# A change to a kernel

A Trainium2 kernel in Tile for eight cores. Each change is traced through the code before it is run; then its result is given, and at the end why.

## The reference

~~~python
import numpy as np
import jax
import jax.numpy as jnp
def _softmax(x, axis=-1):
    return jax.nn.softmax(x, axis=axis)
def _gelu(x):
    return jax.nn.gelu(x, approximate=True)
def _silu(x):
    return jax.nn.silu(x)
def _sigmoid(x):
    return jax.nn.sigmoid(x)
def _layernorm(x, axis=-1, eps=1e-05):
    m = jnp.mean(x, axis=axis, keepdims=True)
    v = jnp.var(x, axis=axis, keepdims=True)
    return (x - m) / jnp.sqrt(v + eps)
def _scatter_add(tgt, idx, src, axis=0):
    return tgt.at[idx].add(src)
def _segment_sum(src, seg, n):
    return jax.ops.segment_sum(src, seg, n)
kernel_name = 'mk_seq_preln_d1_jaxref_r4_848234'
def setup_float32(seed: int=0):
    np.random.seed(seed)
    _w = jnp.asarray
    def _L0_attn_setup():
        import jax, jax.numpy as jnp
        import numpy as np
        N_EMBD = 256
        N_HEAD = 16
        HEAD_DIM = N_EMBD // N_HEAD
        LATENT_DIM = N_EMBD // 2
        B, T = (4, 512)
        key = jax.random.key(0)
        ks = jax.random.split(key, 5)
        def init(k, fan_in, fan_out):
            bound = 1.0 / np.sqrt(fan_in)
            return jax.random.uniform(k, (fan_in, fan_out), jnp.float32, -bound, bound)
        return {'x': jax.random.normal(ks[0], (B, T, N_EMBD), jnp.float32), 'Wc_down': init(ks[1], N_EMBD, LATENT_DIM), 'Wq_up': init(ks[2], LATENT_DIM, N_EMBD), 'Wkv_up': init(ks[3], LATENT_DIM, 2 * HEAD_DIM), 'Wc_proj': init(ks[4], N_EMBD, N_EMBD)}
    _L0_attn_in = _L0_attn_setup()
    def _L0_ffn_setup():
        import jax, jax.numpy as jnp
        import numpy as np
        B, S, N_EMBD = (4, 1024, 256)
        HIDDEN = 4 * N_EMBD
        M_BITS_FC = 3
        M_BITS_PROJ = 3
        BLOCK_K = 32
        def block_quant(v, m_bits, bk):
            *lead, K = v.shape
            vb = v.reshape(*lead, K // bk, bk)
            amax = jnp.max(jnp.abs(vb), axis=-1, keepdims=True)
            tiny = jnp.asarray(2.0 ** (-126), v.dtype)
            e = jnp.floor(jnp.log2(jnp.maximum(amax, tiny)))
            scale = jnp.exp2(e - m_bits)
            q = jnp.round(vb / scale) * scale
            q = vb + jax.lax.stop_gradient(q - vb)
            return q.reshape(v.shape)
        def lowprec_linear(x, w, b, m_bits, bk):
            xq = block_quant(x, m_bits, bk)
            wq = block_quant(w, m_bits, bk)
            return jnp.einsum('bsk,nk->bsn', xq, wq) + b
        key = jax.random.key(0)
        k0, k1, k2 = jax.random.split(key, 3)
        x = jax.random.normal(k0, (B, S, N_EMBD), jnp.float32)
        w_fc = jax.random.normal(k1, (HIDDEN, N_EMBD), jnp.float32) * (1.0 / np.sqrt(N_EMBD))
        b_fc = jnp.zeros((HIDDEN,), jnp.float32)
        w_proj = jax.random.normal(k2, (N_EMBD, HIDDEN), jnp.float32) * (1.0 / np.sqrt(HIDDEN))
        b_proj = jnp.zeros((N_EMBD,), jnp.float32)
        return {'x': x, 'w_fc': w_fc, 'b_fc': b_fc, 'w_proj': w_proj, 'b_proj': b_proj}
    _L0_ffn_in = _L0_ffn_setup()
    _d = {'L0_attn_x': _L0_attn_in['x'], 'L0_attn_Wc_down': _L0_attn_in['Wc_down'], 'L0_attn_Wq_up': _L0_attn_in['Wq_up'], 'L0_attn_Wkv_up': _L0_attn_in['Wkv_up'], 'L0_attn_Wc_proj': _L0_attn_in['Wc_proj'], 'L0_ffn_w_fc': _L0_ffn_in['w_fc'], 'L0_ffn_b_fc': _L0_ffn_in['b_fc'], 'L0_ffn_w_proj': _L0_ffn_in['w_proj'], 'L0_ffn_b_proj': _L0_ffn_in['b_proj']}
    _x0 = _d['L0_attn_x']
    _d['L0_attn_x'] = jax.random.normal(jax.random.fold_in(jax.random.key(0), 1), (8, 1024, 256), dtype=_x0.dtype)
    del _x0
    return _d
def reference_float32(L0_attn_x, L0_attn_Wc_down, L0_attn_Wq_up, L0_attn_Wkv_up, L0_attn_Wc_proj, L0_ffn_w_fc, L0_ffn_b_fc, L0_ffn_w_proj, L0_ffn_b_proj):
    def _L0_attn_ref(x, Wc_down, Wq_up, Wkv_up, Wc_proj):
        import jax, jax.numpy as jnp
        import numpy as np
        N_EMBD = 256
        N_HEAD = 16
        HEAD_DIM = N_EMBD // N_HEAD
        LATENT_DIM = N_EMBD // 2
        B, T = (4, 512)
        Bsz, Tlen, C = x.shape
        latent = x @ Wc_down
        q = (latent @ Wq_up).reshape(Bsz, Tlen, N_HEAD, HEAD_DIM)
        kv = latent @ Wkv_up
        k, v = (kv[..., :HEAD_DIM], kv[..., HEAD_DIM:])
        scale = 1.0 / np.sqrt(HEAD_DIM)
        att = jnp.einsum('bthd,bsd->bhts', q, k) * scale
        causal = jnp.tril(jnp.ones((Tlen, Tlen), dtype=bool))
        att = jnp.where(causal[None, None], att, -jnp.inf)
        att = jax.nn.softmax(att, axis=-1)
        y = jnp.einsum('bhts,bsd->bthd', att, v).reshape(Bsz, Tlen, C)
        return y @ Wc_proj
    def _L0_ffn_ref(x, w_fc, b_fc, w_proj, b_proj):
        import jax, jax.numpy as jnp
        import numpy as np
        B, S, N_EMBD = (4, 1024, 256)
        HIDDEN = 4 * N_EMBD
        M_BITS_FC = 3
        M_BITS_PROJ = 3
        BLOCK_K = 32
        def block_quant(v, m_bits, bk):
            *lead, K = v.shape
            vb = v.reshape(*lead, K // bk, bk)
            amax = jnp.max(jnp.abs(vb), axis=-1, keepdims=True)
            tiny = jnp.asarray(2.0 ** (-126), v.dtype)
            e = jnp.floor(jnp.log2(jnp.maximum(amax, tiny)))
            scale = jnp.exp2(e - m_bits)
            q = jnp.round(vb / scale) * scale
            q = vb + jax.lax.stop_gradient(q - vb)
            return q.reshape(v.shape)
        def lowprec_linear(x, w, b, m_bits, bk):
            xq = block_quant(x, m_bits, bk)
            wq = block_quant(w, m_bits, bk)
            return jnp.einsum('bsk,nk->bsn', xq, wq) + b
        h = lowprec_linear(x, w_fc, b_fc, M_BITS_FC, BLOCK_K)
        h = jax.nn.gelu(h, approximate=False)
        return lowprec_linear(h, w_proj, b_proj, M_BITS_PROJ, BLOCK_K)
    x = L0_attn_x
    x = x + _L0_attn_ref(_layernorm(x, axis=-1), L0_attn_Wc_down, L0_attn_Wq_up, L0_attn_Wkv_up, L0_attn_Wc_proj)
    x = x + _L0_ffn_ref(_layernorm(x, axis=-1), L0_ffn_w_fc, L0_ffn_b_fc, L0_ffn_w_proj, L0_ffn_b_proj)
    return x
_drawn_inputs = setup_float32
def setup_float32(seed=0):
    import zlib
    import numpy as np
    out = dict(_drawn_inputs(seed))
    spreads = {'L0_ffn_b_fc': (0.0, 0.1), 'L0_ffn_b_proj': (0.0, 0.1)}
    factors = {}
    for name, (base, spread) in spreads.items():
        noise = np.random.default_rng([zlib.crc32(name.encode()), seed]).standard_normal(out[name].shape)
        drawn = base * np.exp(spread * noise) if base else spread * noise
        out[name] = jnp.asarray(drawn.astype(out[name].dtype))
    for name, factor in factors.items():
        out[name] = (out[name] * factor).astype(out[name].dtype)
    return out
def setup_inputs():
    return {k: jnp.asarray(v).astype(jnp.bfloat16) for k, v in setup_float32(0).items()}
def reference(**inputs):
    out = reference_float32(**{k: v.astype(jnp.float32) for k, v in inputs.items()})
    return jax.tree.map(lambda v: v.astype(jnp.bfloat16), out)
~~~

## The kernel

This version passes the check below.

~~~python
from concourse import mybir
from concourse.kernels.custom_comms.mesh import tile_mesh_allgather_device
from concourse.masks import make_identity
F32 = mybir.dt.float32
BF = mybir.dt.bfloat16
I32 = mybir.dt.int32
ACT = mybir.ActivationFunctionType
ALU = mybir.AluOpType
AX = mybir.AxisListType
ENG = mybir.EngineType
T = 1024
C = 256
NT = 8
H = 16
HID = 1024
LAST = NT - 1
SAFE = 2.0 ** 64
START = 3500
FULL, LEAST = 2800, 3300
GELU_AT = (6, 12, 6)
def input_shard_spec():
    ax = ("core_a", "core_b", "hbm")
    return {"L0_attn_x": (ax, None, None), "L0_ffn_w_fc": (ax, None), "L0_ffn_w_proj": (None, ax)}
class Order:
    LAT = {"PE": 200, "V": 150, "S": 170, "G": 110, "D": 0, "Q": 1350}
    SAME = {"PE": 0, "V": 127, "S": 120, "G": 100, "D": 0, "Q": 1350}
    def __init__(self, caps):
        self.ops, self.caps, self.pe, self.idle = [], caps, {}, None
    def op(self, eng, cost, fn, deps=(), alloc=None, free=(), cols=0, pad=False):
        if eng == "PE":
            self.pe[len(self.ops)] = (cols, pad)
        self.ops.append((eng, cost, fn, [d for d in deps if d is not None], tuple((alloc or "").split()), tuple(free)))
        return len(self.ops) - 1
    def run(self):
        n = len(self.ops)
        succ = [[] for _ in range(n)]
        for k, o in enumerate(self.ops):
            for d in o[3]:
                succ[d].append(k)
        path = [0] * n
        for k in range(n - 1, -1, -1):
            o = self.ops[k]
            best = 0
            for s in succ[k]:
                lat = self.SAME[o[0]] if self.ops[s][0] == o[0] else self.LAT[o[0]]
                best = max(best, lat + path[s])
            path[k] = best + o[1]
        left = [len(o[3]) for o in self.ops]
        ready = [0] * n
        free_at = {}
        pool = dict(self.caps)
        releases = []
        waiting = {k for k in range(n) if left[k] == 0}
        order, t = [], 0
        fill, stream = {}, []
        while waiting:
            for r in [r for r in releases if r[0] <= t]:
                releases.remove(r)
                pool[r[1]] += 1
            done = False
            for k in sorted(waiting, key=lambda k: -path[k]):
                eng, cost, fn, deps, alloc, free = self.ops[k]
                if ready[k] > t or (eng != "D" and free_at.get(eng, 0) > t):
                    continue
                if any(pool[a] < alloc.count(a) for a in alloc):
                    continue
                if eng == "V" and any(self.ops[q][0] == eng and t < ready[q] < t + cost and path[q] > path[k] + 500
                       and t + cost - ready[q] > ready[q] - t and all(pool[a] for a in self.ops[q][4]) for q in waiting):
                    continue
                for a in alloc:
                    pool[a] -= 1
                if eng == "PE":
                    gap = t - free_at.get("PE", START)
                    fill[k] = 0 if not self.idle else int(0.7 * gap / (0.83 if t < 4000 else 0.5)) // 64 * 64
                    if self.idle and self.pe[k][1]:
                        seen = sum(c for s, c in stream if s > t - 2600)
                        fill[k] = max(0, min(512, LEAST - seen)) // 64 * 64
                        cost += fill[k] // 2
                    stream.append((t, self.pe[k][0] + min(fill[k], 512)))
                end = t + cost
                if eng != "D":
                    free_at[eng] = end
                for f in free:
                    releases.append((end + (0 if eng == "PE" else self.LAT[eng]), f))
                for s in succ[k]:
                    lat = self.SAME[eng] if self.ops[s][0] == eng else self.LAT[eng]
                    ready[s] = max(ready[s], end + lat)
                    left[s] -= 1
                    if left[s] == 0:
                        waiting.add(s)
                waiting.remove(k)
                order.append(k)
                done = True
                break
            if not done:
                gap = min([ready[k] for k in waiting if ready[k] > t] + [f for f in free_at.values() if f > t] + [r[0] for r in releases if r[0] > t]) - t
                seen = sum(c for s, c in stream if s > t - 2600)
                rate = 0.83 if t < 4500 else 0.51
                if self.idle and START < t and free_at.get("PE", 0) <= t and gap > 80 and (seen < FULL or t < 4500) and pool["m"] > 0:
                    c = min(512, max(64, int((0.8 if t > 4500 else 1) * gap / rate) // 64 * 64))
                    stream.append((t, c))
                    free_at["PE"] = t + c * rate
                    order.append(-c)
                    pool["m"] -= 1
                    releases.append((t + c * rate, "m"))
                    continue
                nxt = [ready[k] for k in waiting] + list(free_at.values()) + [r[0] for r in releases]
                t = min(x for x in nxt if x > t)
        self.span = max(free_at.values())
        for k in order:
            if k < 0:
                self.idle(-k)
            elif self.ops[k][2]:
                self.fill = fill.get(k, 0)
                self.ops[k][2]()
def kernel(tc, ins, outs):
    nc = tc.nc
    V, S, G, PE = nc.vector, nc.scalar, nc.gpsimd, nc.tensor
    x = ins["L0_attn_x"][0]
    wc, wq, wkv, wp = (ins["L0_attn_" + n] for n in ("Wc_down", "Wq_up", "Wkv_up", "Wc_proj"))
    wfc, bfc, wpr, bpr = (ins["L0_ffn_" + n] for n in ("w_fc", "b_fc", "w_proj", "b_proj"))
    out = outs[0]
    with (
        tc.sbuf_pool(name="const", bufs=1) as cst,
        tc.sbuf_pool(name="work", bufs=NT) as wk,
        tc.sbuf_pool(name="prob", bufs=12) as pp,
        tc.psum_pool(name="big", bufs=2) as psb,
        tc.psum_pool(name="avp", bufs=1) as psa,
        tc.psum_pool(name="misc", bufs=3) as psm,
    ):
        x_sb = cst.tile([128, NT, C], BF, name="x_sb")
        xr = x.rearrange("(i p) c -> p i c", p=128)
        nc.sync.dma_start(out=x_sb[:, 0:1], in_=xr[:, 0:1])
        wc_sb = cst.tile([128, 2, 128], BF, name="wc_sb")
        nc.scalar.dma_start(out=wc_sb[:], in_=wc[:, :].rearrange("(k p) l -> p k l", p=128))
        wq_sb = cst.tile([128, 256], BF, name="wq_sb")
        nc.scalar.dma_start(out=wq_sb[:], in_=wq[:, :])
        wkv_sb = cst.tile([128, 32], BF, name="wkv_sb")
        nc.sync.dma_start(out=wkv_sb[:], in_=wkv[:, :])
        nc.sync.dma_start(out=x_sb[:, 1:4], in_=xr[:, 1:4])
        nc.sync.dma_start(out=x_sb[:, 4:8], in_=xr[:, 4:8])
        ws_sb = cst.tile([128, 512], BF, name="ws_sb")
        nc.sync.dma_start(out=ws_sb[:, 0:256], in_=wfc[:, :])
        nc.sync.dma_start(out=ws_sb[:, 256:512].rearrange("p (n k) -> p n k", n=2), in_=wpr[:, :].rearrange("(n p) k -> p n k", p=128))
        wp_sb = cst.tile([128, 2, 256], BF, name="wp_sb")
        nc.sync.dma_start(out=wp_sb[:], in_=wp[:, :].rearrange("(k p) c -> p k c", p=128))
        bfc_sb = cst.tile([33, 512], BF, name="bfc_sb")
        G.memset(bfc_sb[:], 0.0)
        bpr_sb = cst.tile([128, C], BF, name="bpr_sb")
        nc.sync.dma_start(out=bfc_sb[0:1], in_=bfc[0:512].unsqueeze(0))
        nc.sync.dma_start(out=bfc_sb[32:33], in_=bfc[512:1024].unsqueeze(0))
        nc.sync.dma_start(out=bpr_sb[:], in_=bpr[:].unsqueeze(0).to_broadcast([128, C]))
        warm = cst.tile([128, 512], BF, name="warm")
        V.memset(warm[:], 0.0)
        idn = cst.tile([128, 128], BF, name="idn")
        make_identity(nc, idn[:])
        wq_pad = cst.tile([128, 16, 32], BF, name="wq_pad")
        V.memset(wq_pad[:], 0.0)
        wk_pad = cst.tile([128, 4, 32], BF, name="wk_pad")
        V.memset(wk_pad[:], 0.0)
        ones = cst.tile([33, 128], BF, name="ones")
        V.memset(ones[:], 1.0)
        prm = cst.tile([128, 32, 4], BF, name="prm")
        bfc_p = cst.tile([33, 4, 32, 4], BF, name="bfc_p")
        one_col = cst.tile([128, 1], BF, name="one_col")
        V.memset(one_col[:], 1.0)
        mhalf = cst.tile([128, 2], F32, name="mhalf")
        G.memset(mhalf[:], -0.5)
        qT = cst.tile([128, NT, 4, 128], BF, name="qT")
        kT = cst.tile([128, NT, 128], BF, name="kT")
        kz = cst.tile([128, NT, 4, 128], BF, name="kz")
        V.memset(kz[:], 0.0)
        v_ext = cst.tile([128, NT, 17], BF, name="v_ext")
        V.memset(v_ext[:, :, 16:17], 1.0)
        latT = cst.tile([128, NT, 128], BF, name="latT")
        rcs = cst.tile([128, NT, H], F32, name="rcs")
        st1 = cst.tile([128, NT, 6], F32, name="st1")
        mv1 = cst.tile([128, NT, 2], F32, name="mv1")
        rs1 = cst.tile([128, NT], F32, name="rs1")
        mv2 = cst.tile([128, NT, 2], F32, name="mv2")
        rs2 = cst.tile([128, NT], F32, name="rs2")
        flags = cst.tile([128, 8], BF, name="flags")
        obuf = cst.tile([128, NT, C], BF, name="obuf")
        every = cst.tile([128, 8, NT, C], BF, name="every")
        wsh = cst.tile([128, 512], BF, name="wsh")
        wall = cst.tile([128, 8, 512], BF, name="wall")
        caps = {"b": 2, "m": 3, "av": 1, "p": 12, "z": 3, "h": 3}
        cur = [Order(caps)]
        def op(*a, **k):
            return cur[0].op(*a, **k)
        class Box:
            pass
        def keep_warm(ps, most=1024):
            n = min(cur[0].fill, most)
            while n >= 64:
                w = min(n, 512)
                PE.matmul(ps[:, 0:w], lhsT=warm[:, 0:128], rhs=warm[:, 0:w], start=True, stop=True)
                n -= w
        def idle(n):
            t = psm.tile([128, 512], F32, name="m")
            PE.matmul(t[:, 0:n], lhsT=warm[:, 0:128], rhs=warm[:, 0:n], start=True, stop=True)
        cur[0].idle = idle
        def bank(most=512):
            t = psm.tile([128, 512], F32, name="m")
            keep_warm(t[:], most)
            return t[:]
        def rstd(r, var, n, dep):
            b = Box()
            def add():
                b.ve = wk.tile([128, n], F32, name="ve", padded_shape=[128, 2])
                G.tensor_scalar(b.ve[:], var, 1e-5, None, op0=ALU.add)
            k = op("G", 180, add, dep)
            return op("G", 350 + 165 * n, lambda: G.tensor_tensor(out=r, in0=b.ve[:], in1=mhalf[:, 0:n], op=ALU.pow), [k])
        def magic(b, n, dep):
            def expo():
                b.e = wk.tile([128, n], I32, name=f"e{n}")
                V.tensor_scalar(b.e[:], b.am.bitcast(I32), 0x7F800000, None, op0=ALU.bitwise_and)
            def scale():
                b.cm = wk.tile([128, n], BF, name=f"cm{n}")
                V.tensor_scalar(b.cm[:], b.e[:].bitcast(F32), 2.0 ** -126, 24.0, op0=ALU.max, op1=ALU.mult)
            return op("V", 80, scale, [op("V", 80, expo, dep)])
        def perm(t):
            return t.rearrange("p (h k b) -> p h k b", k=32, b=4)
        def nat(t):
            return t.rearrange("p (h b k) -> p h k b", b=4, k=32)
        def wide(cm, nh):
            return cm.rearrange("p (h b) -> p h b", b=4).unsqueeze(2).to_broadcast([128, nh, 32, 4])
        din = {0: op("D", 2050, None), 1: op("D", 3900, None), 4: op("D", 5500, None), "wc": op("D", 2600, None),
               "wq": op("D", 3300, None), "ws": op("D", 6500, None), "c": op("D", 8500, None)}
        kq, kk, kv, kd, qps = {}, {}, {}, {}, {}
        pads = {}
        def qkv(i0, n):
            b = Box()
            src = din[0 if i0 == 0 else 1 if i0 < 4 else 4]
            ag = []
            for i in range(i0, i0 + n):
                s = op("V", 335, lambda i=i: V.bn_stats(out=st1[:, i], in_=x_sb[:, i]), [src])
                ag.append(op("V", 75, lambda i=i: V.bn_aggr(out=mv1[:, i], in_=st1[:, i]), [s]))
            if i0 == 0:
                pads["q"] = op("V", 135, lambda: V.tensor_copy(wq_pad[:, :, 0:16], wq_sb[:].rearrange("p (h d) -> p h d", d=16)), [din["wq"]])
                pads["k"] = op("V", 85, lambda: V.tensor_copy(wk_pad[:, :, 0:16], wkv_sb[:, 0:16].unsqueeze(1).to_broadcast([128, 4, 16])), [din["wq"]])
            r = rstd(rs1[:, i0:i0 + n], mv1[:, i0:i0 + n, 1], n, ag)
            tr = []
            def norm(i):
                if i == i0:
                    b.xn = wk.tile([128, n, C], BF, name="xn", padded_shape=[128, 2, C], bufs=4)
                V.tensor_scalar(b.xn[:, i - i0], x_sb[:, i], mv1[:, i, 0:1], rs1[:, i:i + 1], op0=ALU.subtract, op1=ALU.mult)
            def transpose():
                b.tp = bank(4096).bitcast(BF)[:, 0:256 * n].rearrange("p (k n t) -> p k n t", k=2, n=n)
                for i in range(n):
                    for k in range(2):
                        PE.transpose(b.tp[:, k, i], b.xn[:, i, k * 128:(k + 1) * 128], idn[:])
            def xnT():
                b.xnT = wk.tile([128, 2, n, 128], BF, name="xnT", padded_shape=[128, 2, 2, 128], bufs=4)
                V.tensor_copy(b.xnT[:], b.tp[:])
            def lat():
                b.lp = bank()[:, 0:128 * n].rearrange("p (n t) -> p n t", n=n)
                for k in range(2):
                    PE.matmul(b.lp[:].rearrange("p n t -> p (n t)"), lhsT=wc_sb[:, k], rhs=b.xnT[:, k].rearrange("p n t -> p (n t)"), start=(k == 0), stop=(k == 1))
            def kvp():
                b.kp = bank()
                PE.matmul(b.kp[:, 0:n * 128], lhsT=wk_pad[:].rearrange("p g d -> p (g d)"), rhs=latT[:, i0:i0 + n].rearrange("p n t -> p (n t)"), start=True, stop=True, skip_group_check=True)
                for i in range(i0, i0 + n):
                    PE.matmul(b.kp[:, 256 + 16 * (i - i0):272 + 16 * (i - i0)], lhsT=latT[:, i], rhs=wkv_sb[:, 16:32], start=False, stop=True, skip_group_check=True)
            prev = r
            for i in range(i0, i0 + n):
                prev = op("V", 256, lambda i=i: norm(i), [prev])
            t1 = op("PE", 80 + 130 * n, transpose, [prev], alloc="m", cols=256 * n)
            t2 = op("V", 70 + 130 * n, xnT, [t1], free=["m"])
            l1 = op("PE", 80 + 130 * n, lat, [t2, din["wc"]], alloc="m", cols=256 * n)
            l2 = op("V", 70 + 135 * n, lambda: V.tensor_copy(latT[:, i0:i0 + n], b.lp[:]), [l1], free=["m"])
            p1 = op("PE", 100 + 80 * n, kvp, [l2, pads["k"]], alloc="m", cols=144 * n)
            k1 = op("V", 70 + 135 * n, lambda: V.tensor_copy(kT[:, i0:i0 + n], b.kp[:, 0:n * 128].rearrange("p (n t) -> p n t", n=n)), [p1])
            k2 = op("V", 85, lambda: V.tensor_copy(v_ext[:, i0:i0 + n, 0:16], b.kp[:, 256:256 + 16 * n].rearrange("p (n d) -> p n d", d=16)), [k1], free=["m"])
            def spread():
                for g in range(4):
                    r = slice(32 * g, 32 * g + 32)
                    nc.sync.dma_start(out=kz[r, i0:i0 + n, g], in_=kT[r, i0:i0 + n])
            dk = op("D", 2300, spread, [k1])
            for i in range(i0, i0 + n):
                def qp(i=i):
                    qps[i] = bank().rearrange("p (a t) -> p a t", a=4)
                    for a in range(4):
                        PE.matmul(qps[i][:, a], lhsT=wq_pad[:, 4 * a:4 * a + 4].rearrange("p g d -> p (g d)"), rhs=latT[:, i], start=True, stop=True)
                q1 = op("PE", 340, qp, [l2, pads["q"]] + ([k1] if i > i0 else []), alloc="m", cols=512)
                if i <= 2:
                    q2 = op("S", 480, lambda i=i: S.copy(qT[:, i], qps[i][:]), [q1], free=["m"])
                else:
                    q2 = op("V", 600, lambda i=i: V.tensor_copy(qT[:, i], qps[i][:]), [q1], free=["m"])
                kq[i], kk[i], kv[i], kd[i] = q2, k1, k2, dk
        def weights(cc):
            b = Box()
            def amax():
                am = wk.tile([128, 16], F32, name="wam", bufs=1)
                b.am = am[:]
                V.tensor_reduce(am[:], ws_sb[:].rearrange("p (b k) -> p b k", k=32), axis=AX.X, op=ALU.max, apply_absolute_value=True)
            def quant():
                b.z = wk.tile([128, 512], BF, name="wz", bufs=1)
                G.tensor_tensor(out=perm(b.z[:]), in0=nat(ws_sb[:]), in1=wide(b.cm[:], 4), op=ALU.add)
            def transpose():
                b.ps = bank().bitcast(BF)[:, 0:512].rearrange("p (k t) -> p k t", k=4)
                for k in range(4):
                    PE.transpose(b.ps[:, k], b.z[:, k * 128:(k + 1) * 128], prm[:].rearrange("p k b -> p (k b)") if k < 2 else idn[:])
            def send():
                cc.remote_dma_broadcast_einops(wall[:], wsh[:], remote_sem=cc.sems[8], repeat="R p f -> S p R f")
                cc.wait_inc(cc.sems[8], 16, acquire=[wall[:]])
            p = op("V", 140, lambda: V.tensor_copy(prm[:], idn[:].rearrange("p (b k) -> p k b", b=4)), [din[4]])
            m = magic(b, 16, [op("V", 600, amax, [din["ws"]])])
            z = op("G", 1050, quant, [m])
            z = op("V", 340, lambda: V.tensor_tensor(out=perm(b.z[:]), in0=perm(b.z[:]), in1=wide(b.cm[:], 4), op=ALU.subtract), [z])
            t1 = op("PE", 340, transpose, [z, p], alloc="m", cols=512)
            t2 = op("V", 340, lambda: V.tensor_copy(wsh[:], b.ps[:].rearrange("p k n -> p (k n)")), [t1], free=["m"])
            s = op("G", 100, send, [t2])
            bb = op("G", 1020, lambda: G.tensor_copy(bfc_p[:], bfc_sb[:].rearrange("p (h b k) -> p h k b", b=4, k=32)), [din["c"], s])
            return [op("D", 5000, None, [s]), bb]
        ps, pr, avs, act_prev = {}, {}, {}, [None]
        def scores(i, j, half):
            tiled = i < 2
            def f():
                sp = psb.tile([128, 2, 512], F32, name="sp", tag="b")
                keep_warm(sp[:, 0])
                for gb in range(2):
                    g = 2 * half + gb
                    if tiled:
                        PE.matmul(sp[:, gb], lhsT=kT[32 * g:32 * g + 32, j], rhs=qT[32 * g:32 * g + 32, i], start=True, stop=True,
                                  tile_position=(32 * g, 0))
                    else:
                        PE.matmul(sp[:, gb], lhsT=kz[:, j, g], rhs=qT[:, i].rearrange("p a t -> p (a t)"), start=True, stop=True)
                ps[i, j, half] = sp
            if tiled:
                return op("PE", 380, f, [kk[j], kq[i]], alloc="b", cols=256, pad=True)
            return op("PE", 430, f, [kd[j], kq[i]], alloc="b", cols=1024)
        def expo(i, j, half, dep):
            def f():
                p = pp.tile([128, 2, 4, 128], BF, name="p")
                S.activation(p[:].rearrange("p g a t -> p (g a t)"), ps.pop((i, j, half))[:].rearrange("p g n -> p (g n)"), ACT.Exp, scale=0.25)
                pr[i, j, half] = p
            def sel():
                pf = pr[i, j, half][:].rearrange("p g a t -> p (g a) t")
                G.affine_select(out=pf, in_=pf, pattern=[[0, 8], [1, 128]], compare_op=ALU.is_ge, fill=0.0, base=0, channel_multiplier=-1)
            k = op("S", 925, f, [dep, act_prev[0]], alloc="p", free=["b"])
            act_prev[0] = k
            return op("G", 1040, sel, [k]) if i == j else k
        def attend(i, j, half, deps, first, last):
            def f():
                if first:
                    avs[i] = psa.tile([128, H, 17], F32, name="av")
                for gb in range(2):
                    for a in range(4):
                        PE.matmul(avs[i][:, 4 * a + 2 * half + gb], lhsT=pr[i, j, half][:, gb, a], rhs=v_ext[:, j],
                                  start=(first and gb == 0 and a == 0), stop=last, skip_group_check=True)
            return op("PE", 280, f, deps + [kv[j]], alloc="av" if first else None, free=["p"], cols=136)
        x1bs, xqTs, kx = {}, {}, {}
        def mid(i, dep, y0=None):
            b = Box()
            fast = i >= LAST - 1
            def y():
                b.y = wk.tile([128, H, 16], BF, name="y", bufs=3)
                V.tensor_tensor(out=b.y[:], in0=avs[i][:, :, 0:16], in1=rcs[:, i].unsqueeze(2).to_broadcast([128, H, 16]), op=ALU.mult)
            def flip():
                yf = b.y[:].rearrange("p h d -> p (h d)")
                b.tp = bank().bitcast(BF)[:, 0:256].rearrange("p (k t) -> p k t", k=2)
                for k in range(2):
                    PE.transpose(b.tp[:, k], yf[:, k * 128:(k + 1) * 128], idn[:])
            def yT():
                b.yT = wk.tile([128, 2, 128], BF, name="yT", bufs=3)
                V.tensor_copy(b.yT[:], b.tp[:])
            def proj():
                b.op = bank()[:, 0:C]
                for k in range(2):
                    PE.matmul(b.op[:], lhsT=b.yT[:, k], rhs=wp_sb[:, k], start=(k == 0), stop=(k == 1))
            def x1():
                b.x1 = wk.tile([128, C], F32, name="x1", bufs=3)
                V.tensor_tensor(out=b.x1[:], in0=b.op[:], in1=x_sb[:, i], op=ALU.add)
            def x1b():
                x1bs[i] = wk.tile([128, C], F32, name="x1b")
                G.tensor_tensor(out=x1bs[i][:], in0=b.x1[:], in1=bpr_sb[:], op=ALU.add)
            def stats():
                b.st = wk.tile([128, 6], F32, name="st2", bufs=3)
                V.bn_stats(out=b.st[:], in_=b.x1[:])
            b.mv, b.r = mv2[:, i], rs2[:, i:i + 1]
            def xc():
                b.xc = wk.tile([128, C], F32, name="xc", bufs=3)
                if fast:
                    V.tensor_scalar(b.xc[:], b.x1[:], b.mv[:, 0:1], None, op0=ALU.subtract)
                else:
                    V.tensor_scalar(b.xc[:], b.x1[:], b.mv[:, 0:1], b.r, op0=ALU.subtract, op1=ALU.mult)
            def amax():
                am = wk.tile([128, 8], F32, name="am1")
                b.am = am[:]
                V.tensor_reduce(am[:], b.xc[:].rearrange("p (b k) -> p b k", k=32), axis=AX.X, op=ALU.max, apply_absolute_value=True)
            def quant():
                b.z = wk.tile([128, C], BF, name="zx", bufs=3)
                G.tensor_tensor(out=perm(b.z[:]), in0=nat(b.xc[:]), in1=wide(b.cm[:], 2), op=ALU.add)
            def quant_half(h):
                if h == 0:
                    b.z = wk.tile([128, C], BF, name="zx", bufs=3)
                w = slice(128 * h, 128 * h + 128)
                V.scalar_tensor_tensor(out=b.z[:, w].rearrange("p (k b) -> p k b", b=4), in0=b.xc[:, w].rearrange("p (b k) -> p k b", b=4), scalar=b.r,
                                       in1=b.cm[:, 4 * h:4 * h + 4].unsqueeze(1).to_broadcast([128, 32, 4]), op0=ALU.mult, op1=ALU.add)
            def turn():
                b.ps = bank().bitcast(BF)[:, 0:256].rearrange("p (k t) -> p k t", k=2)
                for k in range(2):
                    PE.transpose(b.ps[:, k], b.z[:, k * 128:(k + 1) * 128], idn[:])
            def xqT():
                xqTs[i] = wk.tile([128, 2, 128], BF, name="xqT")
                V.tensor_copy(xqTs[i][:], b.ps[:])
            if y0 is None:
                k = krc[i] = op("V", 165, lambda: V.reciprocal(rcs[:, i], avs[i][:, :, 16]), [dep])
                k = op("V", 335, y, [k], free=["av"])
            else:
                b.y, k = y0, None
            k = op("PE", 200, flip, [k], alloc="m", cols=256)
            k = op("V", 200, yT, [k], free=["m"])
            k = op("PE", 330, proj, [k], alloc="m", cols=512)
            k1 = op("V", 335, x1, [k, din["c"]], free=["m"])
            k = op("V", 335, stats, [k1])
            k = op("V", 75, lambda: V.bn_aggr(out=b.mv, in_=b.st[:]), [k])
            r = rstd(b.r, b.mv[:, 1:2], 1, [k])
            kx1[i] = op("G", 620, x1b, [k1])
            k = op("V", 325, xc, [k if fast else r])
            k = op("V", 335, amax, [k])
            if fast:
                k = op("V", 75, lambda: V.tensor_scalar(b.am, b.am, b.r, None, op0=ALU.mult), [k, r])
            k = magic(b, 8, [k])
            if fast:
                k0 = op("V", 200, lambda: quant_half(0), [k])
                k = op("V", 200, lambda: quant_half(1), [k0])
            else:
                k = op("G", 620, quant, [k])
            k = op("V", 200, lambda: V.tensor_tensor(out=perm(b.z[:]), in0=perm(b.z[:]), in1=wide(b.cm[:], 2), op=ALU.subtract), [k])
            k = op("PE", 200, turn, [k], alloc="m", cols=256)
            kx[i] = op("V", 200, xqT, [k], free=["m"])
        kx1, krc = {}, {}
        def ffn(i, kw, send, load, cc=None):
            b = Box()
            parts = 2 if i == LAST else 1
            n = HID // parts
            nh = n // 128
            bf = bfc_p[:].rearrange("p h k b -> p (h k b)")
            small = i == 1 and cc is not None
            def bias():
                if small:
                    b.hp = [bank(0), bank(0)]
                else:
                    t = psb.tile([128, 2, 512], F32, name="hp", tag="b")
                    b.hp = [t[:, 0], t[:, 1]]
                    b.both = t[:].rearrange("p a n -> p (a n)")
                for q in range(2):
                    PE.matmul(b.hp[q], lhsT=ones[32 * q:32 * q + 1], rhs=bf[32 * q:32 * q + 1], start=True, stop=False, tile_position=(32 * q, 0))
            def ffn1(q, k):
                    PE.matmul(b.hp[q], lhsT=xqTs[i][:, k], rhs=wall[:, q * 4:(q + 1) * 4, k * 128:(k + 1) * 128], start=False, stop=(k == 1))
            def gelu(q):
                if q == 0:
                    b.hs = wk.tile([128, HID], F32, name="hs")
                w = slice(q * n, (q + 1) * n)
                if small:
                    for a in range(2):
                        S.activation(b.hs[:, 512 * a:512 * a + 512], b.hp[a], ACT.Gelu)
                else:
                    S.activation(b.hs[:, w], b.both[:, w], ACT.Gelu)
            f0 = op("PE", 430, bias, kw, alloc="m m" if small else "b")
            f = []
            for q in range(2):
                k = f0
                for c in range(2):
                    k = op("PE", 270 + 55 * (c == 0), lambda q=q, c=c: ffn1(q, c), [kx[i], k] + kw, cols=512)
                f.append(k)
            fp = None
            for q in range(parts):
                g = op("S", 70 + 853 // parts + 50 * small + (1283 if load and q == 0 else 0), lambda q=q: gelu(q), (f if parts == 1 else [f[q]]) + [act_prev[0]],
                       free=["m", "m"] if small else ["b"] if q == parts - 1 else [])
                act_prev[0] = g
                w = slice(q * n, (q + 1) * n)
                d = Box()
                def amax(d=d, w=w):
                    am = wk.tile([128, 4 * nh], F32, name=f"am{4 * nh}")
                    d.am = am[:]
                    V.tensor_reduce(d.am.rearrange("p (h b) -> p h b", b=4), b.hs[:, w].rearrange("p (h k b) -> p h b k", k=32, b=4), axis=AX.X, op=ALU.max, apply_absolute_value=True)
                def quant(eng, d=d, w=w, q=q):
                    if not hasattr(b, "z"):
                        b.z = wk.tile([128, HID], BF, name="zh", bufs=3)
                    eng.tensor_tensor(out=perm(b.z[:, w]), in0=perm(b.hs[:, w]), in1=wide(d.cm[:], nh), op=ALU.add)
                def sub(d=d, w=w):
                    V.tensor_tensor(out=perm(b.z[:, w]), in0=perm(b.z[:, w]), in1=wide(d.cm[:], nh), op=ALU.subtract)
                def turn(u, d=d, q=q):
                    if u == 0:
                        d.ps = bank().bitcast(BF)[:, 0:128 * nh].rearrange("p (m t) -> p m t", t=128)
                    for m in range(4 * u, 4 * u + 4):
                        PE.transpose(d.ps[:, m], b.z[:, q * n + m * 128:q * n + (m + 1) * 128], idn[:])
                def hqT(eng, d=d, q=q):
                    if not hasattr(b, "hqT"):
                        b.hqT = wk.tile([128, 8, 128], BF, name="hqT", bufs=3)
                    (eng.copy if eng is S else eng.tensor_copy)(b.hqT[:, q * nh:(q + 1) * nh], d.ps[:])
                def ffn2(u, q=q):
                    if q == 0 and u == 0:
                        b.fp = bank()[:, 0:C]
                    for m in range(q * nh + 2 * u, q * nh + 2 * u + 2):
                        PE.matmul(b.fp[:], lhsT=b.hqT[:, m], rhs=wall[:, m, 256:512], start=(m == 0), stop=(m == 7))
                k = op("V", 68 + 1066 // parts, amax, [g])
                k = magic(d, 4 * nh, [k])
                if parts == 1 or q == 1:
                    k = op("G", 30 + 2050 // parts, lambda quant=quant: quant(G), [k], alloc="z" if q == 0 else None)
                else:
                    k = op("V", 600, lambda quant=quant: quant(V), [k], alloc="z" if q == 0 else None)
                k = op("V", 68 + 534 // parts, sub, [k])
                for u in range(nh // 4):
                    k = op("PE", 270, lambda u=u, turn=turn: turn(u), [k], alloc=None if u else "m h" if q == 0 else "m", free=["z"] if q == parts - 1 and u == nh // 4 - 1 else [], cols=512)
                if parts == 1 or q == 1:
                    k = op("V", 66 + 534 // parts, lambda hqT=hqT: hqT(V), [k], free=["m"])
                else:
                    k = op("S", 480, lambda hqT=hqT: hqT(S), [k, act_prev[0]], free=["m"])
                for u in range(nh // 2):
                    fp = op("PE", 270, lambda u=u, ffn2=ffn2: ffn2(u), [k, fp], alloc="m" if q == 0 and u == 0 else None, free=["h"] if q == parts - 1 and u == nh // 2 - 1 else [], cols=512)
            def add():
                V.tensor_tensor(out=obuf[:, i], in0=b.fp[:], in1=x1bs[i][:], op=ALU.add)
            k = op("V", 335, add, [fp, kx1[i]], free=["m"])
            k = op("G", 300, lambda: send(i), [k])
            k = op("Q", 1460, None, [op("D", 400, None, [k])])
            op("D", 1500, None, [op("Q", 1590, None, [k])])
        bad = cst.tile([1, 1], I32, name="bad")
        def verdict(cc, deps):
            b = Box()
            b.t = cst.tile([128, 3], F32, name="safe")
            b.ok = cst.tile([128, 1], BF, name="ok")
            b.n = cst.tile([1, 1], F32, name="nok")
            rf = rcs[:].rearrange("p i h -> p (i h)")
            def send():
                cc.remote_dma_broadcast_einops(flags[:].unsqueeze(2), b.ok[:], remote_sem=cc.sems[9], repeat="R p f -> S p R f")
                cc.wait_inc(cc.sems[9], 16, acquire=[flags[:]])
            def count():
                b.ps = bank(0)
                PE.matmul(b.ps[0:1, 0:8], lhsT=one_col[:], rhs=flags[:], start=True, stop=True)
            k1 = op("V", 210, lambda: V.tensor_reduce(b.t[:, 0:1], rf, axis=AX.X, op=ALU.max), deps)
            k2 = op("V", 210, lambda: V.tensor_reduce(b.t[:, 1:2], rf, axis=AX.X, op=ALU.min), deps)
            k = op("V", 70, lambda: V.tensor_scalar(b.t[:, 2:3], b.t[:, 0:1], SAFE, None, op0=ALU.is_le), [k1])
            k = op("V", 130, lambda: V.scalar_tensor_tensor(out=b.ok[:], in0=b.t[:, 1:2], scalar=1.0 / SAFE, in1=b.t[:, 2:3], op0=ALU.is_ge, op1=ALU.mult), [k, k2])
            k = op("D", 4000, None, [op("G", 300, send, [k])])
            k = op("PE", 100, count, [k], alloc="m")
            k = op("V", 90, lambda: V.tensor_reduce(b.n[:], b.ps[0:1, 0:8], axis=AX.X, op=ALU.add), [k], free=["m"])
            op("D", 6000, None, [op("V", 70, lambda: V.tensor_scalar(bad[:], b.n[:], 1023.5, None, op0=ALU.is_lt), [k])])
        def exact(i):
            n = (i + 1) * 128
            y = wk.tile([128, H, 16], BF, name="y", bufs=3)
            for h in range(H):
                a, g = h // 4, h % 4
                sp = psb.tile([128, 2, 512], F32, name="sp", tag="b")
                for c in range(0, n, 512):
                    w = min(512, n - c)
                    PE.matmul(sp[:, c // 512, 0:w], lhsT=qT[32 * g:32 * g + 32, i, a], rhs=kT[32 * g:32 * g + 32].rearrange("p j s -> p (j s)")[:, c:c + w],
                              start=True, stop=True, tile_position=(32 * g, 0))
                sc = wk.tile([128, NT, 128], F32, name="hs")
                V.tensor_copy(sc[:].rearrange("p j s -> p (j s)")[:, 0:n], sp[:].rearrange("p b n -> p (b n)")[:, 0:n])
                G.affine_select(out=sc[:, i], in_=sc[:, i], pattern=[[-1, 128]], compare_op=ALU.is_ge, fill=-3.0e38, base=0, channel_multiplier=1)
                m = wk.tile([128, 3], F32, name="mx", bufs=3)
                V.tensor_reduce(m[:, 0:1], sc[:, 0:i + 1], axis=AX.XY, op=ALU.max)
                V.tensor_scalar(m[:, 1:2], m[:, 0:1], -0.25, None, op0=ALU.mult)
                p = pp.tile([128, NT, 128], BF, name="p")
                S.activation(p[:, 0:i + 1], sc[:, 0:i + 1], ACT.Exp, bias=m[:, 1:2], scale=0.25, accum_out=m[:, 2:3])
                V.reciprocal(m[:, 0:1], m[:, 2:3])
                pt = bank(0).bitcast(BF).rearrange("p (j s) -> p j s", j=NT)
                for j in range(i + 1):
                    PE.transpose(pt[:, j], p[:, j], idn[:])
                pT = pp.tile([128, NT, 128], BF, name="p")
                V.tensor_copy(pT[:, 0:i + 1], pt[:, 0:i + 1])
                o = bank(0)
                for j in range(i + 1):
                    PE.matmul(o[:, 0:16], lhsT=pT[:, j], rhs=v_ext[:, j, 0:16], start=(j == 0), stop=(j == i))
                V.tensor_scalar(y[:, h], o[:, 0:16], m[:, 0:1], None, op0=ALU.mult)
            return y
        with (
            tc.collective(replica_groups=[list(range(8))], shared_outs=[every[:], wall[:], flags[:]], sems=10) as cc,
            tc.manual_schedule(engines={ENG.PE, ENG.Activation, ENG.DVE, ENG.Pool}),
        ):
            def send(i):
                cc.remote_dma_broadcast_einops(every[:, :, i], obuf[:, i], remote_sem=cc.sems[i], repeat="R p f -> S p R f")
                cc.wait_inc(cc.sems[i], 16, acquire=[every[:, :, i]])
                nc.sync.dma_start(out=out[:, i * 128:(i + 1) * 128, :].rearrange("r p c -> p r c"), in_=every[:, :, i])
            for i0, n in ((0, 1), (1, 1), (2, 2), (4, 2), (6, 2)):
                qkv(i0, n)
            kw = weights(cc)
            for i in range(NT):
                order = [i] + list(range(i))
                ready = {}
                for c, (j, half) in enumerate((j, h) for j in order for h in range(2)):
                    if (i, c) == GELU_AT[:2]:
                        for g in range(GELU_AT[2]):
                            ffn(g, kw, send, g == 0, cc)
                    ready[j, half] = expo(i, j, half, scores(i, j, half))
                first = None
                js = list(range(i)) + [i]
                for j in js:
                    for half in range(2):
                        first = attend(i, j, half, [ready[j, half], first], (j, half) == (js[0], 0), (j, half) == (js[-1], 1))
                mid(i, first)
            verdict(cc, list(krc.values()))
            for g in range(GELU_AT[2], NT):
                ffn(g, kw, send, g == GELU_AT[2])
            hot = psb.tile([128, 2, 512], F32, name="hot", tag="b")
            for r in range(8):
                PE.matmul(hot[:, 0], lhsT=warm[:, 0:128], rhs=warm[:], start=True, stop=True)
            cur[0].run()
        mine = nc.dram_tensor("mine", [T, C], BF)
        everyone = nc.dram_tensor("everyone", [8, T, C], BF)
        again = nc.values_load(bad[0:1, 0:1], min_val=0, max_val=1)
        with tc.If(again > 0):
            for k in din:
                din[k] = None
            for i in range(NT):
                y = exact(i)
                cur[0], act_prev[0] = Order(caps), None
                cur[0].fill = 0
                mid(i, None, y)
                ffn(i, [], lambda i: nc.sync.dma_start(out=mine[:].rearrange("(i p) c -> p i c", p=128)[:, i], in_=obuf[:, i]), False)
                cur[0].run()
            tile_mesh_allgather_device(tc, everyone[:], mine[:], replica_groups=[list(range(8))])
            nc.sync.dma_start(out=out[:, :, :], in_=everyone[:])
~~~

## The check

Each version is built for the chip and then run in the instruction-level simulator with its race detector on. The run must end, and the outputs must be finite and agree with the reference within bounds. A version can fail by a data race, a semaphore race, a deadlock, NaN or inf, wrong values, a read of memory that it has not written, or a refusal by the build. The simulator fills memory that was never written with NaN and refuses most reads of bytes that still belong to an earlier tile. Tile gives a tile its slot at its first write; tiles of one tag take their slots in the order in which the code first writes them, while other ready work may be reordered; a deadlock over slots is found when the kernel is built.

## Change 1, to the kernel above

~~~diff
--- before.py
+++ after.py
@@ -17,7 +17,7 @@
 SAFE = 2.0 ** 64
 START = 3500
 FULL, LEAST = 2800, 3300
-GELU_AT = (6, 12, 6)
+GELU_AT = (5, 12, 5)
 def input_shard_spec():
     ax = ("core_a", "core_b", "hbm")
     return {"L0_attn_x": (ax, None, None), "L0_ffn_w_fc": (ax, None), "L0_ffn_w_proj": (None, ax)}
@@ -31,6 +31,8 @@
             self.pe[len(self.ops)] = (cols, pad)
         self.ops.append((eng, cost, fn, [d for d in deps if d is not None], tuple((alloc or "").split()), tuple(free)))
         return len(self.ops) - 1
+    def bias(self, n):
+        return [0] * n
     def run(self):
         n = len(self.ops)
         succ = [[] for _ in range(n)]
@@ -46,6 +48,8 @@
                 best = max(best, lat + path[s])
             path[k] = best + o[1]
         left = [len(o[3]) for o in self.ops]
+        pes = sum(o[0] == "PE" for o in self.ops)
+        path = [p + b for p, b in zip(path, self.bias(n))]
         ready = [0] * n
         free_at = {}
         pool = dict(self.caps)
@@ -70,6 +74,7 @@
                 for a in alloc:
                     pool[a] -= 1
                 if eng == "PE":
+                    pes -= 1
                     gap = t - free_at.get("PE", START)
                     fill[k] = 0 if not self.idle else int(0.7 * gap / (0.83 if t < 4000 else 0.5)) // 64 * 64
                     if self.idle and self.pe[k][1]:
@@ -96,7 +101,7 @@
                 gap = min([ready[k] for k in waiting if ready[k] > t] + [f for f in free_at.values() if f > t] + [r[0] for r in releases if r[0] > t]) - t
                 seen = sum(c for s, c in stream if s > t - 2600)
                 rate = 0.83 if t < 4500 else 0.51
-                if self.idle and START < t and free_at.get("PE", 0) <= t and gap > 80 and (seen < FULL or t < 4500) and pool["m"] > 0:
+                if self.idle and pes and START < t and free_at.get("PE", 0) <= t and gap > 80 and (seen < FULL or t < 4500) and pool["m"] > 0:
                     c = min(512, max(64, int((0.8 if t > 4500 else 1) * gap / rate) // 64 * 64))
                     stream.append((t, c))
                     free_at["PE"] = t + c * rate
~~~

### Trace

1. Hunks in order.
 - `GELU_AT = (5, 12, 5)`: moves the trigger `(i, c) == GELU_AT[:2]`, the count `range(GELU_AT[2])`, the start of the tail loop, and which tail tile gets `load`. It touches every `ffn` emission of the main path, `obuf`, `every`, `cc.sems[i]` and `out`.
 - `def bias(self, n)`: a new method returning `n` zeros.
 - `pes = sum(...)` and `path = [p + b ...]`: a counter of PE ops, and the zeros added to the priorities.
 - `pes -= 1`: one decrement per scheduled PE op.
 - `if self.idle and pes and ...`: filler matmuls into tag `m` stop once no PE op is left.

2. Is `bias` safe? `path` has length `n` and `self.bias(n)` has length `n`, so `zip` drops nothing. The result is a list, and `path[k]` and `path[q]` index it as before. Inside `ffn` a local `def bias()` exists, but `self.bias` is an attribute lookup on the Order, so the two names do not meet. Adding 0 leaves the sort keys as they were.

3. Can `pes` stall `run`? The sum is taken over the original ops only, and each is scheduled once, so it ends at 0. Fillers are appended as negative entries and are not counted. When `pes` is 0 and nothing can issue, control reaches `nxt = [...]` and `t = min(x for x in nxt if x > t)`. The remaining V, G, Q or D ops have a future `ready`, a busy engine or a pending release there, so `t` advances. Only useless trailing matmuls disappear; each writes its own `m` tile that nobody reads. Closed by the `nxt` lines.

4. The trigger, by hand. The loop is `order = [i] + list(range(i))`, with `c` enumerating `(j, h) for j in order for h in range(2)`, so `c` runs over 2(i+1) values.
 - i = 0: c is 0..1.
 - i = 4: c is 0..9.
 - i = 5: order is [5,0,1,2,3,4], 6 entries, c is 0..11.
 - i = 6: 7 entries, c is 0..13.
 - i = 7: c is 0..15.
 With the old value (6, 12) the pair occurs at i = 6, since 12 ≤ 13. With (5, 12) it would need c = 12 at i = 5, whose last c is 11. At i = 6 and 7, c does reach 12, but the pair is then (6, 12) or (7, 12), and equality with (5, 12) fails. So the body `for g in range(GELU_AT[2]): ffn(g, kw, send, g == 0, cc)` never executes.

5. Does another line emit those tiles? The tail is `for g in range(GELU_AT[2], NT)`, which is now 5, 6, 7. On the main path tiles 0 to 4 get no `ffn` outside the conditional. Had the trigger fired, `kx[i]` and `kx1[i]` for 0..4 would have been available from `mid(0..4)`; that part is consistent but unused.

6. What follows for the data? `obuf[:, i]` is written only in `add` inside `ffn`, and `send(i)` is called only there. So for i = 0..4 there is no broadcast into `every[:, :, i]`, no `wait_inc` on `cc.sems[i]`, and no `nc.sync.dma_start(out=out[:, i * 128:(i + 1) * 128, :]...)`. Rows 0..639 of each of the 8 batches in `out` are not written on this path; rows 640..1023 are.

7. Does the recovery branch write them? `with tc.If(again > 0)` contains a DMA over all of `out`, via `everyone`. It is taken only when `bad` is 1. `verdict` depends on `krc.values()`, filled by all eight `mid` calls, and counts `flags`. With 128 partitions times 8 ranks good the sum is 1024, so `is_lt` 1023.5 gives 0. The inputs are layer-normed normals with small weights, so the softmax denominators lie far inside 2^±64 and the branch is skipped. Nothing in `verdict` observes missing sends.

8. Could a hang come first? The sender and the waiter of `cc.sems[0..4]` sit in the same `send`, and all ranks run the same code, so increments and waits vanish together. Semaphores 5, 6, 7, 8 and 9 keep both sides. In `run`, the pools `z`, `h`, `m` and `b` see fewer users, and the dangling `kx` ops simply have no successors. The tiles `xqT` and `x1b` have 8 slots each and their unread holders need no reader. No cycle appears.

9. Does the shortened path read unwritten bytes? For tiles 5..7, `wall` is acquired after `sems[8]`, `bfc_p` is ordered through `kw`, and `xqTs[i]` comes from `mid(i)`. `small` needs i == 1 with `cc`, so it never occurs here. `hot` and the fillers read `warm`, which is memset. No such read is found before the end.

10. Weighing. The scheduler edits are neutral. The certain fault on every schedule is the dead trigger: 5 of 8 row tiles of the output are never stored. The output memory there keeps its never-written fill, which is NaN in this simulator, so the finiteness test is expected to catch it. Wrong values would be the alternative label if the output buffer began as zeros, and an unwritten-memory label is the other neighbour. Forecast: failure by NaN in the output.

Verdict before the run: it produces NaN or inf (chance of passing: 2 in 100).

### Result

The version gave wrong values.

~~~text
AssertionError: relative error 7.901378e-01 > 2e-2
assert 0.7901378039568286 < 0.02
~~~

## Trying a fix

Steps 4 to 6 found it: `(5, 12, 5)` never matches, so five of eight row tiles are never stored. The reported relative error, 0.790138, is close to sqrt(5/8) = 0.790569, which fits rows left near zero. A reachable `c` is needed; 10 again starts the last earlier `j`.

~~~diff
--- before.py
+++ after.py
@@ -18,5 +18,5 @@
 START = 3500
 FULL, LEAST = 2800, 3300
-GELU_AT = (5, 12, 5)
+GELU_AT = (5, 10, 5)
 def input_shard_spec():
     ax = ("core_a", "core_b", "hbm")
~~~

At i = 5, `c` runs from 0 to 11, so 10 fires once; the conditional emits tiles 0 to 4 and the tail 5 to 7. `mid(0)` to `mid(4)` precede it, so every `kx` and `kx1` entry exists. The remaining risk is the new emission order: early `bias` ops hold `b` or `m` slots, and unmodelled three-slot tags could close a cycle. Longer paths of the preceding scores make that unlikely. Chance of passing: 88 in 100.

The patched version passed the check.

The run confirms that with `GELU_AT = (5, 10, 5)` the build finds no slot deadlock and the outputs agree; the patched version was not run on a chip. The patch cures the fault. It keeps the iteration `i = 5` and the count of five, and gives up only the 12 that the change left in place. The `bias` and `pes` hunks passed together with it, and no run tested either alone.

## Why change 1 failed

The rule comes from the code: a tile reaches `out` on the main path only through an emitted `ffn`, and the two loops over `GELU_AT[2]` cover all eight tiles only if the pair in `GELU_AT[:2]` occurs. `c` stops at 2(i+1) - 1, so the old pair (6, 12) was protected by a last `c` of 13. That unstored rows read as zeros is likely, inferred from the size of the error. A chip, not run, would also leave these rows unwritten, whatever they held before.

The trace in hindsight. Steps 4 to 6 hold. Step 10 went wrong in naming the symptom: "The output memory there keeps its never-written fill, which is NaN in this simulator". It carried the fill stated for memory over to the external output tensor without evidence that this tensor is filled so. The same step named the alternative, wrong values if the buffer began as zeros, and ranked it lower. The printed code shows that nothing on the main path reads the missing rows of `out`, so no NaN could arise on the way. It does not show what an unstored output holds; only the run's error points to zeros.

Step 7 holds as far as the result goes: had the `tc.If` branch run, its last DMA would have written all of `out`. The run also ended without a hang, as steps 3 and 8 expected.

To carry over. When a trigger constant paired with a loop counter is changed, count whether the counter reaches that value in the named iteration, and list which output rows are lost if it does not. Do not assume NaN for an output row that is never stored: here the error matched zeros.
